# Pipelining the next layer's projection into the block-sum loop of the dense graph-convolution path (scalar, tensor and vector engines)

A Trainium2 kernel in raw Bass, reviewed for correctness before it was run.

## The reference

~~~python
import numpy as np
import jax
import jax.numpy as jnp
def _softmax(x, axis=-1):
    return jax.nn.softmax(x, axis=axis)
def _gelu(x):
    return jax.nn.gelu(x, approximate=True)
def _silu(x):
    return jax.nn.silu(x)
def _sigmoid(x):
    return jax.nn.sigmoid(x)
def _layernorm(x, axis=-1, eps=1e-05):
    m = jnp.mean(x, axis=axis, keepdims=True)
    v = jnp.var(x, axis=axis, keepdims=True)
    return (x - m) / jnp.sqrt(v + eps)
def _scatter_add(tgt, idx, src, axis=0):
    return tgt.at[idx].add(src)
def _segment_sum(src, seg, n):
    return jax.ops.segment_sum(src, seg, n)
kernel_name = 'mk_gnn_resnorm_d2_gnn_r8_679d80'
def setup_inputs(seed: int=0):
    np.random.seed(seed)
    _w = jnp.asarray
    def _rec_inputs():
        import jax
        import jax.numpy as jnp
        _gk = jax.random.key(seed)
        x = -0.0005121 + 1.001 * jax.random.normal(jax.random.fold_in(_gk, 1), (12500, 64), jnp.float32)
        src = jax.random.randint(jax.random.fold_in(_gk, 2), (400000,), 0, 12500, jnp.int32)
        dst = jax.random.randint(jax.random.fold_in(_gk, 3), (400000,), 0, 12500, jnp.int32)
        _o = jnp.argsort(dst, stable=True)
        src = src[_o]
        dst = dst[_o]
        return (x, src, dst)
    x, src, dst = _rec_inputs()
    def _L0_gnn_setup():
        import jax, jax.numpy as jnp
        import numpy as np
        N_NODES = 6250
        N_EDGES = 100000
        D_IN = 64
        D_HID = 128
        D_OUT = 64
        key = jax.random.key(seed)
        k0, k1, k2, k3 = jax.random.split(key, 4)
        x = jax.random.normal(k0, (N_NODES, D_IN), dtype=jnp.float32)
        edge_index = jax.random.randint(k1, (2, N_EDGES), 0, N_NODES, dtype=jnp.int32)
        W1 = jax.random.normal(k2, (2 * D_IN, D_HID), dtype=jnp.float32) * 0.05
        b1 = jnp.zeros((D_HID,), dtype=jnp.float32)
        W2 = jax.random.normal(k3, (D_HID, D_OUT), dtype=jnp.float32) * 0.05
        b2 = jnp.zeros((D_OUT,), dtype=jnp.float32)
        return {'x': x, 'edge_index': edge_index, 'W1': W1, 'b1': b1, 'W2': W2, 'b2': b2}
    _L0_gnn_all = _L0_gnn_setup()
    _L0_gnn_in = {k: v for k, v in _L0_gnn_all.items() if k in ('W1', 'b1', 'W2', 'b2')}
    del _L0_gnn_all
    def _L1_gnn_setup():
        import jax, jax.numpy as jnp
        import numpy as np
        N_NODES = 12500
        N_EDGES = 200000
        HIDDEN = 64
        def gcn_conv(x, edge_index, W, b):
            n = x.shape[0]
            h = x @ W
            loop = jnp.arange(n, dtype=edge_index.dtype)
            src = jnp.concatenate([edge_index[0], loop])
            dst = jnp.concatenate([edge_index[1], loop])
            deg = jax.ops.segment_sum(jnp.ones_like(dst, dtype=h.dtype), dst, num_segments=n)
            dinv = jnp.where(deg > 0, jax.lax.rsqrt(jnp.maximum(deg, 1e-12)), 0.0)
            norm = dinv[src] * dinv[dst]
            msg = h[src] * norm[:, None]
            out = jax.ops.segment_sum(msg, dst, num_segments=n)
            return out + b
        key = jax.random.key(seed)
        k = jax.random.split(key, 6)
        x = jax.random.normal(k[0], (N_NODES, HIDDEN), dtype=jnp.float32)
        edge_index = jax.random.randint(k[1], (2, N_EDGES), 0, N_NODES, dtype=jnp.int32)
        s = 1.0 / np.sqrt(HIDDEN)
        W1 = jax.random.normal(k[2], (HIDDEN, HIDDEN), dtype=jnp.float32) * s
        b1 = jnp.zeros((HIDDEN,), dtype=jnp.float32)
        W2 = jax.random.normal(k[3], (HIDDEN, HIDDEN), dtype=jnp.float32) * s
        b2 = jnp.zeros((HIDDEN,), dtype=jnp.float32)
        return {'x': x, 'edge_index': edge_index, 'W1': W1, 'b1': b1, 'W2': W2, 'b2': b2}
    _L1_gnn_all = _L1_gnn_setup()
    _L1_gnn_in = {k: v for k, v in _L1_gnn_all.items() if k in ('W1', 'b1', 'W2', 'b2')}
    del _L1_gnn_all
    return {'x': x, 'src': src, 'dst': dst, 'L0_gnn_W1': _L0_gnn_in['W1'], 'L0_gnn_b1': _L0_gnn_in['b1'], 'L0_gnn_W2': _L0_gnn_in['W2'], 'L0_gnn_b2': _L0_gnn_in['b2'], 'L1_gnn_W1': _L1_gnn_in['W1'], 'L1_gnn_b1': _L1_gnn_in['b1'], 'L1_gnn_W2': _L1_gnn_in['W2'], 'L1_gnn_b2': _L1_gnn_in['b2']}
def reference(x, src, dst, L0_gnn_W1, L0_gnn_b1, L0_gnn_W2, L0_gnn_b2, L1_gnn_W1, L1_gnn_b1, L1_gnn_W2, L1_gnn_b2):
    import jax
    import jax.numpy as jnp
    def _L0_gnn_ref(x, edge_index, W1, b1, W2, b2):
        import jax, jax.numpy as jnp
        import numpy as np
        N_NODES = 6250
        N_EDGES = 100000
        D_IN = 64
        D_HID = 128
        D_OUT = 64
        row, col = (edge_index[0], edge_index[1])
        x_row = x[row]
        x_col = x[col]
        h = jnp.concatenate([x_row, x_col - x_row], axis=1)
        h = jax.nn.relu(h @ W1 + b1)
        h = h @ W2 + b2
        out = jax.ops.segment_max(h, row, num_segments=x.shape[0])
        out = jnp.where(jnp.isfinite(out), out, jnp.zeros_like(out))
        return out
    def _L1_gnn_ref(x, edge_index, W1, b1, W2, b2):
        import jax, jax.numpy as jnp
        import numpy as np
        N_NODES = 12500
        N_EDGES = 200000
        HIDDEN = 64
        def gcn_conv(x, edge_index, W, b):
            n = x.shape[0]
            h = x @ W
            loop = jnp.arange(n, dtype=edge_index.dtype)
            src = jnp.concatenate([edge_index[0], loop])
            dst = jnp.concatenate([edge_index[1], loop])
            deg = jax.ops.segment_sum(jnp.ones_like(dst, dtype=h.dtype), dst, num_segments=n)
            dinv = jnp.where(deg > 0, jax.lax.rsqrt(jnp.maximum(deg, 1e-12)), 0.0)
            norm = dinv[src] * dinv[dst]
            msg = h[src] * norm[:, None]
            out = jax.ops.segment_sum(msg, dst, num_segments=n)
            return out + b
        h = gcn_conv(x, edge_index, W1, b1)
        h = jax.nn.relu(gcn_conv(h, edge_index, W1, b1))
        h = gcn_conv(h, edge_index, W2, b2)
        return jax.nn.log_softmax(h, axis=1)
    edge_index = jnp.stack([src, dst])
    x = _layernorm(x + _L0_gnn_ref(x, edge_index, L0_gnn_W1, L0_gnn_b1, L0_gnn_W2, L0_gnn_b2), axis=-1)
    x = _layernorm(x + _L1_gnn_ref(x, edge_index, L1_gnn_W1, L1_gnn_b1, L1_gnn_W2, L1_gnn_b2), axis=-1)
    return x
_drawn_inputs = setup_inputs
def setup_inputs(seed=0):
    import zlib
    import numpy as np
    out = dict(_drawn_inputs(seed))
    spreads = {'L0_gnn_b1': (0.0, 0.1),
     'L0_gnn_b2': (0.0, 0.1),
     'L1_gnn_b1': (0.0, 0.1),
     'L1_gnn_b2': (0.0, 0.1)}
    factors = {}
    for name, (base, spread) in spreads.items():
        noise = np.random.default_rng([zlib.crc32(name.encode()), seed]).standard_normal(out[name].shape)
        drawn = base * np.exp(spread * noise) if base else spread * noise
        out[name] = jnp.asarray(drawn.astype(out[name].dtype))
    for name, factor in factors.items():
        out[name] = (out[name] * factor).astype(out[name].dtype)
    return out
~~~

## The kernel before

This version passed the check below.

Parts that the change does not touch are left out, as marked.

~~~python
import concourse.bass as bass
from concourse import mybir
from contextlib import ExitStack
P = 128
N_NODES, CH, HID = 12500, 64, 128
N_EDGES = 400000
NBLK = -(-N_NODES // P)
LAST = N_NODES - (NBLK - 1) * P
NC = NBLK * CH
LOGW = 12
W = 1 << LOGW
SORTED = P * W
NODE_BITS = 14
LOW = (1 << NODE_BITS) - 1
REAL = 0x20000000
PAD = 0x30000000
TILES = 16
NCH = -(-N_EDGES // (P * TILES))
NCH += NCH % 2
NT = NCH * TILES
HALF = TILES // 2
GROUPS = TILES // 4
CREDIT = 8
BIG = 1.5e38
PAD_VALUE = 2.0 ** -31
EPS = 1e-5
DB = 256
NDB = NBLK * P // DB
BUCKETS = NBLK * NDB
BCOLS = -(-BUCKETS // P)
MOST = P
MOST_SAME = 16
SB = 7
SRC_GROUP = 14
PARTS = [9, 9] + [8] * 10
SPLIT = 2048.0
PAIRS = NBLK // 2
PPI = 7
SIGNS = 8
WINDOW_END = NBLK * P - P
def gnn(nc, x, src, dst, w1, b1, w2, b2, cw1, cb1, cw2, cb2, out):
    f32, bf16, i32, f16 = mybir.dt.float32, mybir.dt.bfloat16, mybir.dt.int32, mybir.dt.float16
    ALU, ACT, AX = mybir.AluOpType, mybir.ActivationFunctionType, mybir.AxisListType
    ctx = ExitStack()
    with ctx:
        def sb(name, shape, dt):
            return ctx.enter_context(nc.sbuf_tensor(name, shape, dt))
        def sem(name):
            return ctx.enter_context(nc.semaphore(name))
        def dram(name, shape, dt):
            return nc.dram_tensor(name, shape, dt, kind="Internal").ap()
# ... lines 52 to 65 left out
        X = sb("X", [P, NC], f32)
        NE = N_EDGES // P
        EX = sb("EX", [P, NC], f32)
        HP = sb("HP", [P, NC], f32)
        arena = sb("arena", [P, 2 * W], f32)
        keyb = [arena[:, 0:W], arena[:, W:2 * W]]
        TMP = arena[:, 0:NC]
        U = sb("U", [P, 15872], f32)
# ... lines 74 to 93 left out
        CT = max(PARTS) * SB * DB // 4
# ... lines 95 to 106 left out
        R = sb("R", [P, 2, 512], f32)
        S = sb("S", [CH, 2, 512], f32)
# ... lines 109 to 169 left out
        ps = ctx.enter_context(nc.psum_tensor("ps", [P, 8, 512], f32))
# ... lines 171 to 225 left out
        KEY_BUF = len(plan) % 2
        NTURN = len(turn_from)
        TURNS = [0, NTURN + 1, 2 * NTURN + 1]
        QCOLS = [NBLK, BCOLS, NBLK]
        QUERIED = [0, NBLK, NBLK + BCOLS]
        STEPS = PAIRS // PPI
        FUSED = NCH // NDB
        FGROUPS = FUSED * GROUPS
        PHASES = FGROUPS + 2
        BPAIRS = NBLK // 2
        EARLY_PAIRS = NDB // 2 - 2
# ... lines 237 to 240 left out
        by_tile = keyb[1 - KEY_BUF].rearrange("p (q f) -> p q f", q=P)
        def hold(eng, *waits):
            for signal, value in waits:
                eng.wait_ge(signal, value)
# ... lines 245 to 247 left out
        def _(sp):
# ... lines 249 to 258 left out
            for k, (w, b) in enumerate(((cw1, cb1), (cw1, cb1), (cw2, cb2))):
                for h in range(2):
                    sp.dma_start(w_cv[h * CH:(h + 1) * CH, k * P + h * CH:k * P + (h + 1) * CH], w).then_inc(ld_cw, 16)
                sp.dma_start(b_cv[:, k * CH:(k + 1) * CH], b.partition_broadcast(P)).then_inc(ld_cw, 16)
            def load_edges():
# ... lines 264 to 269 left out
            with sp.Fori(0, STEPS, 1) as k:
                for n, table in enumerate((A_v, B_v)):
                    sp.wait_ge(t_copied, k * 2 + (n + 1))
                    sp.dma_start(table[bass.ds(k, 1)].rearrange("o p c d -> (o p) c d"),
                                 HP[:, n * nA:(n + 1) * nA].rearrange("p (c d) -> p c d", d=HID)).then_inc(t_stored, 16)
            def sort_io(k):
                sp.wait_ge(heads_ready, k + 1)
# ... lines 277 to 315 left out
            store_early(NDB // 2, 0)
            sp.wait_ge(early_out[0], (NDB // 2 + 1) * 16)
            sp.sem_inc(early_free, 1)
            def pass_io(mask_row, chunks_before):
# ... lines 320 to 325 left out
                with sp.Fori(0, NCH // 2, 1) as i:
                    for k in range(2):
# ... lines 328 to 334 left out
                        sp.wait_ge(out_copied, g + (CREDIT + GROUPS))
                        sp.dma_start(rows[bass.ds(c, 1)].rearrange("o p n -> (o p) n"), outr[:, k, :]).then_inc(outd[k], 16)
                    sp.wait_ge(outd[1], (i * 2 + (chunks_before + 2)) * 8)
                    sp.sem_inc(out_free, 1)
# ... lines 339 to 352 left out
            with sp.Else():
                rows = d_rows.rearrange("(c p k) d -> c p (k d)", p=P, k=TILES)
                def load(c, k):
# ... lines 356 to 358 left out
                    sp.dma_start(loc[k], d_local[0, edges].partition_broadcast(P)).then_inc(win_in[k], 16)
                    sp.dma_start(window[k], d_a[bass.ds(first, P), :]).then_inc(win_in[k], 16)
                load(0, 0)
                load(1, 1)
                with sp.Fori(0, NDB, 1) as d:
                    stored_lots = 0
                    for n in range(FUSED):
# ... lines 366 to 376 left out
                        hold(sp, (out_copied, g + (CREDIT + GROUPS)))
                        sp.dma_start(rows[bass.ds(c, 1)].rearrange("o p n -> (o p) n"), outr[:, k, :]).then_inc(outd[k], 16)
                        for lot in range(stored_lots, share((n + 1) * GROUPS + 1).stop // 7):
                            hold(sp, (count_copied, d * BPAIRS + (lot * 7 + 7 + CREDIT)))
                            half = SRC_GROUP * DB // 2
                            sp.dma_start(d_count[bass.ds(d, 1), :, lot * half:(lot + 1) * half].rearrange("o p n -> (o p) n"),
                                         ctile_out[:, lot, :]).then_inc(c_out[lot], 16)
                            if lot:
                                sp.wait_ge(c_out[lot - 1], d * 16 + 16)
                                sp.sem_inc(count_free, 1)
                            stored_lots = lot + 1
# ... lines 388 to 394 left out
            with sp.If(general > 0):
# ... lines 396 to 398 left out
                with sp.Fori(0, 3, 1) as r:
                    sp.wait_ge(h_ready, r + 1)
                    sp.dma_start(d_h.rearrange("(c p) d -> p c d", p=P),
                                 HP[:, :].rearrange("p (c d) -> p c d", d=CH)).then_inc(h_out, 16)
                    pass_io(d_keep[0, :], (r + 1) * NCH)
            with sp.Else():
                sp.wait_ge(degrees_done, 1)
                NP = len(PARTS)
                with sp.Fori(0, 3, 1) as r, sp.Fori(0, NDB // SB, 1) as nb:
                    n = r * SB + nb
                    for a, width in enumerate(PARTS):
                        s0 = sum(PARTS[:a])
                        sp.wait_ge(ct_used, n * NP + (a - 2 + CREDIT))
                        row = d_count[bass.ds(nb * SB, SB), :, s0 * DB // 2:(s0 + width) * DB // 2]
                        sp.dma_start(ct_load[a % 3][:, 0:SB * width * DB // 2].rearrange("p (d n) -> p d n", d=SB),
                                     row.rearrange("d p n -> p d n")).then_inc(ct_in[a % 3], 16)
            sp.wait_ge(stored, 32)
        @block.gpsimd
        def _(pool):
# ... lines 418 to 420 left out
            nc.gpsimd.iota(qbi[:], [[P, BCOLS]], base=0, channel_multiplier=1).then_inc(made, 1)
            nc.gpsimd.iota(iota_i[:], [[1, DB]], base=0, channel_multiplier=0).then_inc(made, 1)
            for t, base, step in ((ident, 0, -1), (shift, 1, -1)):
                nc.gpsimd.affine_select(out=t[:], in_=t[:], compare_op=ALU.not_equal, fill=1.0, base=base,
# ... lines 425 to 431 left out
            def gather(dst, table, index, signal):
                nc.gpsimd.indirect_dma_start(dst, None, table, bass.IndirectOffsetOnAxis(ap=index, axis=0)).then_inc(signal, 16)
            def sub_head_rows(k):
                pool.wait_ge(rows1_chosen, k + 1)
# ... lines 436 to 442 left out
            def search_rows(k):
                sub_head_rows(k)
                key_row_rows(k)
            pool.wait_ge(t_stored, 32 * STEPS)
            sub_head_rows(0)
            def gather_early(i, k):
                lot = i * 2 + k
                pool.wait_ge(early_free, lot + (CREDIT - 1))
                cols = bass.ds(lot * (FUSED * TILES) + (FUSED - 1) * TILES, TILES)
                nc.gpsimd.tensor_copy(stg[:, k, 0:TILES], idx_lo[:, cols]).then_inc(early_staged, 1)
# ... lines 453 to 456 left out
            BEFORE = 2
# ... lines 458 to 480 left out
            nc.gpsimd.iota(EX[:, 0:BCOLS * P].bitcast(i32), [[1, BCOLS * P]], base=REAL >> 15,
                           channel_multiplier=0).then_inc(cols_made, 1)
            def pass_gather(chunks_before, lots, width, per):
                with pool.Fori(0, NCH // 2, 1) as i:
                    for k in range(2):
# ... lines 486 to 535 left out
        def _(act):
            act.wait_ge(ld_x, 32)
            nA = 2 * PPI * HID
            with act.Fori(0, STEPS, 1) as k:
                nc.scalar.copy(stage[:], X[:, bass.ds(k * (PPI * P), PPI * P)]).then_inc(staged, 1)
                act.wait_ge(t_turned, k + 1)
                nc.scalar.copy(stageT[:], psf[:, 0:PPI * P]).then_inc(t_evac, 1)
                for h in range(2):
                    act.wait_ge(t_proj, k * 2 + (h + 1))
                    nc.scalar.copy(HP[:, h * nA:(h + 1) * nA], psf[:, h * 2048:h * 2048 + nA]).then_inc(t_copied, 1)
                act.wait_ge(t_stored, k * 32 + 32)
            def odd_banks(k):
                for n in range(NTURN + (k != 1)):
                    for b in range(1, 8, 2):
                        act.wait_ge(turned, 8 * (TURNS[k] + n) + b + 1)
                        if n < NTURN:
                            dst_cols = keyb[1 - turn_from[n]][:, b * 512:(b + 1) * 512]
                            nc.scalar.copy(dst_cols, ps[:, b, :]).then_inc(odd_copied, 1)
                        else:
                            dst_cols = by_tile[:, :, 4 * b:4 * b + 4]
                            nc.scalar.copy(dst_cols, ps[:, b, :].rearrange("p (j q) -> p q j", j=4)).then_inc(odd_copied, 1)
            odd_banks(0)
            odd_banks(1)
            for h in range(2):
                act.wait_ge(b_turned, h + 1)
                half = BCOLS // 2 * P
                nc.scalar.copy(arena[:, h * half:(h + 1) * half], psf[:, 0:half]).then_inc(b_copied, 1)
            def copy_rows(c, k, g, before, bank):
                G = (before + c) * GROUPS + g
                act.wait_ge(o_ready, G + (CREDIT + 1))
                if g == 0:
                    act.wait_ge(out_free, before + c + (CREDIT - 1))
                nc.scalar.copy(outr[:, k, g * 4 * CH:(g + 1) * 4 * CH], ps[:, bank, 0:4 * CH]).then_inc(out_copied, 1)
            act.sem_inc(relu_done, CREDIT)
            act.sem_inc(out_copied, CREDIT)
            act.sem_inc(count_copied, CREDIT)
            def relu(c, g):
                G = c * GROUPS + g
# ... lines 574 to 576 left out
            def copy_counts(d, pairs):
                for m in pairs:
# ... lines 579 to 581 left out
                    nc.scalar.copy(ctile[:, m // 7, m % 7 * 512:(m % 7 + 1) * 512], ps[:, 5 + m % 2, :],
                                   saturate=False).then_inc(count_copied, 1)
            act.wait_ge(b_ready, 1)
            act.wait_ge(flag_ready, 1)
# ... lines 586 to 594 left out
            with act.Else():
                with act.Fori(0, NDB, 1) as d:
                    for f in range(PHASES):
                        if f < FGROUPS:
                            n, k, g = place(f)
                            relu(d * FUSED + n, g)
                        copy_counts(d, share(f)[0:2])
                        if f >= 2:
                            n, k, g = place(f - 2)
                            copy_rows(d * FUSED + n, k, g, 0, 4)
                        copy_counts(d, share(f)[2:])
            act.wait_ge(var_ready, 1)
            nc.scalar.activation(sd[:], mu[:], ACT.Sqrt).then_inc(rooted, 1)
            def copy_turned(r):
                with act.Fori(0, STEPS, 1) as k:
                    act.wait_ge(t_turned, r * STEPS + k + (STEPS + 1))
                    nc.scalar.copy(stageT[:], psf[:, 0:PPI * P]).then_inc(t_evac, 1)
            with act.If(general > 0):
                odd_banks(2)
                act.wait_ge(deg_ready, 1)
                nc.scalar.activation(dinv[:], e_deg[:], ACT.Sqrt).then_inc(rooted, 1)
                with act.Fori(0, 3, 1) as r:
                    copy_turned(r)
                    with act.Fori(0, NCH // 2, 1) as i:
                        for k in range(2):
                            for g in range(GROUPS):
                                copy_rows(i * 2 + k, k, g, (r + 1) * NCH, 4 + g % 2)
            with act.Else():
                act.wait_ge(deg_ready, 1)
                nc.scalar.activation(dinv[:], e_deg[:], ACT.Sqrt).then_inc(rooted, 1)
                with act.Fori(0, 3, 1) as r:
                    copy_turned(r)
                    with act.Fori(0, NDB // SB, 1) as n:
                        act.wait_ge(acc_ready, r * SB + n + 1)
                        nc.scalar.copy(sums, psf[:, 0:SB * DB]).then_inc(acc_copied, 1)
            act.wait_ge(shifted_down, 1)
            nc.scalar.activation(TMP, EX[:], ACT.Exp).then_inc(exped, 1)
            act.wait_ge(sum_ready, 1)
            nc.scalar.activation(mu[:], sd[:], ACT.Ln).then_inc(logged, 1)
            act.wait_ge(var_ready, 2)
            nc.scalar.activation(sd[:], mu[:], ACT.Sqrt).then_inc(rooted, 1)
            act.wait_ge(out_ready, 1)
            act.dma_start(out[0:(NBLK - 1) * P, :].rearrange("(c p) d -> p c d", p=P),
                          X[:, 0:(NBLK - 1) * CH].rearrange("p (c d) -> p c d", d=CH)).then_inc(stored, 16)
            act.dma_start(out[(NBLK - 1) * P:, :], X[0:LAST, (NBLK - 1) * CH:NC]).then_inc(stored, 16)
            act.wait_ge(stored, 32)
        @block.tensor
        def _(pe):
            pe.wait_ge(made, 9)
            pe.wait_ge(setup_done, 1)
            nA = 2 * PPI * HID
            with pe.Fori(0, STEPS, 1) as k:
                pe.wait_ge(staged, k + 1)
                for j in range(PPI):
                    last = nc.tensor.transpose(psf[:, j * P:(j + 1) * P], stage[:, j * P:(j + 1) * P], ident[:])
                last.then_inc(t_turned, 1)
                pe.wait_ge(t_evac, k + 1)
                for h in range(2):
                    for j in range(PPI):
                        o = psf[:, h * 2048 + j * 2 * P:h * 2048 + (j + 1) * 2 * P]
                        nc.tensor.matmul(o, ones1[:], b1r[:, h * 2 * P:(h + 1) * 2 * P], start=True, stop=False)
                        last = nc.tensor.matmul(o, stageT[:, j * P:(j + 1) * P], w_ab[:, h * 2 * P:(h + 1) * 2 * P],
                                                start=False, stop=True)
                    last.then_inc(t_proj, 1)
            pe.wait_ge(t_copied, 2 * STEPS)
            def turns(k):
                for n in range(NTURN + (k != 1)):
                    pe.wait_ge(turn_in, TURNS[k] + n + 1)
                    from_buf = keyb[turn_from[n] if n < NTURN else KEY_BUF]
                    for b in range(8):
                        for j in range(4):
# ... lines 666 to 670 left out
                nc.tensor.matmul(ps[:, 0, 0:n], shift[:], cle[:, 1:n + 1], start=True, stop=False)
                nc.tensor.matmul(ps[:, 0, 0:n], wrap[:], cle[:, 0:n], start=False, stop=True).then_inc(shifted, 1)
            turns(0)
            turns(1)
            pe.wait_ge(flag_in, 1)
            nc.tensor.matmul(ps[0:1, 1, 0:1], fl[:, 2:3], ones_c[:], start=True, stop=True).then_inc(flag_in, 1)
            for h in range(2):
                pe.wait_ge(b_shifted, h + 1)
# ... lines 679 to 688 left out
            def second_product(c, g):
                G = c * GROUPS + g
                pe.wait_ge(relu_done, G + (CREDIT + 1))
                pe.wait_ge(scan_done, G + (CREDIT - 1))
                nc.tensor.matmul(ps[0:CH, 2 + g % 2, :], w2s[:], R[:, g % 2, :], start=True, stop=True).then_inc(m_ready, 1)
            def rows_back(c, g, before, bank, banks):
                G = (before + c) * GROUPS + g
# ... lines 696 to 733 left out
            with pe.Else():
                nc.tensor.matmul(ps[:, 7, 0:NBLK], zrow[:], orow[:, 0:NBLK], start=True, stop=False)
                with pe.Fori(0, NDB, 1) as d:
                    for f in range(PHASES):
                        if f < FGROUPS:
                            n, k, g = place(f)
                            G = d * FGROUPS + f
# ... lines 741 to 751 left out
                            nc.tensor.matmul(ps[:, g % 2, :], window[k], one_a[g % 2],
                                             start=False, stop=True).then_inc(t_ready, 1)
                        count(d, share(f)[0:1])
                        if 0 <= f - 1 < FGROUPS:
# ... lines 756 to 761 left out
                        count(d, share(f)[2:])
                nc.tensor.matmul(ps[:, 7, 0:NBLK], zrow[:], orow[:, 0:NBLK], start=False, stop=True).then_inc(deg_summed, 1)
            pe.wait_ge(ld_cw, 144)
            def project(r):
                with pe.Fori(0, STEPS, 1) as k:
                    pe.wait_ge(h_staged, r * STEPS + k + 1)
                    for j in range(PPI):
                        last = nc.tensor.transpose(psf[:, j * P:(j + 1) * P], stage[:, j * P:(j + 1) * P], ident[:])
                    last.then_inc(t_turned, 1)
                    pe.wait_ge(t_evac, r * STEPS + k + (STEPS + 1))
                    for j in range(PPI):
                        last = nc.tensor.matmul(psf[:, 1024 + j * P:1024 + (j + 1) * P], stageT[:, j * P:(j + 1) * P],
                                                w_cv[:, bass.ds(r * P, P)], start=True, stop=True)
                    last.then_inc(t_proj, 1)
            with pe.If(general > 0):
                turns(2)
                pe.wait_ge(order_done, 3)
                with pe.Fori(0, 3, 1) as r:
                    project(r)
                    with pe.Fori(0, NCH // 2, 1) as i:
                        for k in range(2):
                            c = i * 2 + k
                            for g in range(GROUPS + 1):
                                if g in (0, GROUPS // 2):
                                    pe.wait_ge(gath_cv[k][g * 2 // GROUPS], (r * (NCH // 2) + i) * (16 * HALF) + 16 * HALF)
                                if g < GROUPS:
                                    G = ((r + 1) * NCH + c) * GROUPS + g
                                    hold(pe, (scan_done, G + (CREDIT - 1)))
                                    for t in range(4):
                                        a = k * TILES * CH + (4 * g + t) * CH
                                        last = nc.tensor.transpose(ps[0:CH, 2 + g % 2, t * P:(t + 1) * P],
                                                                   arena[:, a:a + CH], ident[:])
                                    last.then_inc(m_ready, 1)
                                if g >= 1:
                                    rows_back(c, g - 1, (r + 1) * NCH, 4 + (g - 1) % 2, 2)
            with pe.Else():
                pe.sem_inc(ct_used, CREDIT)
                BANKS = [(b * 512, min(512, SB * DB - b * 512)) for b in range(-(-SB * DB // 512))]
                with pe.Fori(0, 3, 1) as r:
                    project(r)
                    pe.wait_ge(top_ready, r + 1)
                    nc.tensor.transpose(ps[0:1, 4, 0:P], top[:], ident[:]).then_inc(top_row, 1)
                    pe.wait_ge(top_one, r + 1)
                    nc.tensor.matmul(ps[:, 4, 0:1], ones1[:], one1[:], start=True, stop=True).then_inc(top_all, 1)
                    hold(pe, (parts_ready, r + 1))
                    with pe.Fori(0, NDB // SB, 1) as n:
                        m = r * SB + n
                        for b, (c0, width) in enumerate(BANKS):
                            nc.tensor.matmul(ps[:, b, 0:width], zrow[:], orow[:, 0:width], start=True, stop=False)
                        for a, lot in enumerate(PARTS):
                            hold(pe, (ct_in[a % 3], m * (16 * len(PARTS) // 3) + 16 * (a // 3 + 1)))
                            cv = ct[a % 3][:, 0:SB * lot * DB].rearrange("p (d n) -> p d n", d=SB)
                            for s0 in range(lot):
                                for b, (c0, width) in enumerate(BANKS):
                                    dsts = cv[:, c0 // DB:(c0 + width) // DB, s0 * DB:(s0 + 1) * DB]
                                    last = nc.tensor.matmul(ps[:, b, 0:width].rearrange("p (d n) -> p d n", n=DB),
                                                            parts[:, sum(PARTS[:a]) + s0, :], dsts, start=False, stop=False)
                            last.then_inc(ct_used, 1)
                        for b, (c0, width) in enumerate(BANKS):
                            last = nc.tensor.matmul(ps[:, b, 0:width], zrow[:], orow[:, 0:width], start=False, stop=True)
                        last.then_inc(acc_ready, 1)
                        pe.wait_ge(acc_copied, m + 1)
                        hold(pe, (sb_done, m + CREDIT))
                        for c in range(SB * DB // P):
                            last = nc.tensor.matmul(psf[:, 2048 + c * CH:2048 + (c + 1) * CH], sums[:, c * P:(c + 1) * P],
                                                    join[:], start=True, stop=True)
                        last.then_inc(joined, 1)
        @block.vector
        def _(dve):
            def bc_in(t, n=CH):
                return t[:, :, None].to_broadcast([P, NBLK, n])
            def bc_out(t):
                return t[:, None, :].to_broadcast([P, NBLK, CH])
            def nodes(t):
                return t[:, :].rearrange("p (c d) -> p c d", d=CH)
            for t in (X[:, (NBLK - 1) * CH:NC], w_ab[:], w_cv[:], b1r[:], ident[:], shift[:], wrap[:], cle[:],
                      prevk[:], S[:], join[:], zrow[:], fl[:]):
                nc.vector.memset(t, 0.0)
            for t in (orow, ones_b, ones_c):
                nc.vector.memset(t[:], 1.0)
            nc.vector.memset(ones1[:], 1.0).then_inc(cleared, 1)
            nc.vector.memset(low_cv[:], -2.0 * BIG)
            nc.vector.memset(sgn[:], 1.0)
            dve.drain()
            nc.vector.memset(low_cv[:, 1:2], 0.0)
            dve.wait_ge(made, 9)
            nc.vector.tensor_scalar(qi[:], qi[:], NODE_BITS, REAL | LOW, ALU.logical_shift_left, ALU.bitwise_or)
            nc.vector.tensor_scalar(qbi[:], qbi[:], 15, REAL, ALU.logical_shift_left, ALU.bitwise_or)
            nc.vector.tensor_copy(iota_r[:], iota_i[:])
            nc.vector.tensor_copy(pcolf[:], pcol[:])
            for j in range(SIGNS - 1):
                nc.vector.tensor_scalar(bit[:, j:j + 1], pcol[:], j, 1, ALU.logical_shift_right, ALU.bitwise_and)
            dve.drain()
            nc.vector.tensor_scalar(sgn[:, 0:SIGNS - 1], bit[:, 0:SIGNS - 1], -2.0, 1.0, ALU.mult, ALU.add)
            dve.drain()
            nc.vector.tensor_copy(flip[:, 0:1], sgn[:, 0:1])
            nc.vector.tensor_tensor(flip[:, 1:SIGNS], sgn[:, 0:SIGNS - 1], sgn[:, 1:SIGNS], ALU.mult)
            dve.wait_ge(ld_w, 128)
            for h in range(2):
# ... lines 861 to 892 left out
            def bucket_keys():
# ... lines 894 to 910 left out
                dve.drain()
            def network(k, steps=range(len(plan))):
                turn = sum(kind == "turn" for kind, L, d in plan[:steps[0]])
                for n in steps:
# ... lines 915 to 928 left out
            def segments(k):
# ... lines 930 to 940 left out
                if k == 0:
# ... lines 942 to 953 left out
                    nc.vector.tensor_scalar(fl[:, 3:4], fl[:, 3:4], float(P - 1), None, ALU.is_gt)
                nc.vector.tensor_scalar(pen[:, :], keep[:, :], 2 * BIG, -BIG, ALU.mult, ALU.add).then_inc(masks_ready, 1)
                for b in range(0, 8, 2):
                    dve.wait_ge(turned, 8 * (TURNS[k] + NTURN) + b + 1)
# ... lines 958 to 962 left out
            def search(k, queries, op, stages=range(3)):
# ... lines 964 to 967 left out
                rows = HP[:, 0:n * CH].rearrange("p (c d) -> p c d", d=CH)
                def bc(width):
                    return queries[:, :, None].to_broadcast([P, n, width])
                if 0 in stages:
# ... lines 972 to 989 left out
                if 2 in stages:
# ... lines 991 to 995 left out
                    nc.vector.scalar_tensor_tensor(cle[:, 1:n + 1], r1[:, 0:n], float(CH), sd[:, 0:n],
                                                   ALU.mult, ALU.add).then_inc(counts_ready, 1)
                dve.drain()
            def ends(k):
# ... lines 1000 to 1054 left out
            dve.drain()
            nc.vector.tensor_scalar(i2[:, 0:BCOLS], i1[:, 0:BCOLS], 1.0, None, ALU.add).then_inc(starts_ready, 1)
            H = BCOLS // 2
            for h in range(2):
# ... lines 1059 to 1077 left out
            NBC = BCOLS * P
            turned_keys, nums = arena[:, 0:NBC].bitcast(i32), HP[:, 0:NBC].bitcast(i32)
            nc.vector.tensor_scalar(nums, turned_keys, 8, P - 1, ALU.logical_shift_right, ALU.bitwise_and)
            dve.drain()
            dve.wait_ge(early_free, NDB + CREDIT)
            nc.vector.tensor_copy(vS, nums)
            dve.drain()
# ... lines 1085 to 1092 left out
            dve.drain()
            nc.vector.tensor_scalar(vD, HP[:, 0:NBC], -1.0, None, ALU.add).then_inc(b_ready, 1)
            dve.drain().then_inc(order_done, 1)
            def scan(G, k, g, op0, op1):
# ... lines 1097 to 1108 left out
            def layer_norm(t, n):
# ... lines 1110 to 1119 left out
                dve.drain()
                nc.vector.tensor_scalar(mu[:], sd[:], 1.0 / CH, EPS, ALU.mult, ALU.add).then_inc(var_ready, 1)
                dve.wait_ge(rooted, n)
                nc.vector.reciprocal(mu[:], sd[:])
# ... lines 1124 to 1137 left out
            with dve.Else():
# ... lines 1139 to 1158 left out
                nc.vector.tensor_copy(deg[:], ps[:, 7, 0:NBLK])
                dve.wait_ge(count_free, NDB * 7 + CREDIT)
            dve.wait_ge(g_end, 16 * NBLK)
            nc.vector.tensor_tensor(nodes(EX), nodes(EX), bc_out(b2b), ALU.add)
# ... lines 1163 to 1179 left out
            def inverse_roots(degrees):
                nc.vector.tensor_scalar(e_deg[:], degrees[:], 1.0, 1e-12, ALU.add, ALU.max).then_inc(deg_ready, 1)
                dve.wait_ge(rooted, 2)
                nc.vector.reciprocal(dinv[:], dinv[:])
                dve.drain()
            def project(r):
                with dve.Fori(0, STEPS, 1) as k:
                    nc.vector.tensor_copy(stage[:], EX[:, bass.ds(k * (PPI * P), PPI * P)]).then_inc(h_staged, 1)
                    dve.wait_ge(t_proj, r * STEPS + k + (2 * STEPS + 1))
                    nc.vector.tensor_tensor(HP[:, bass.ds(k * (PPI * P), PPI * P)].rearrange("p (c d) -> p c d", d=CH),
                                            psf[:, 1024:1024 + PPI * P].rearrange("p (c d) -> p c d", d=CH),
                                            dinv[:, bass.ds(k * n2, n2)][:, :, None].to_broadcast([P, n2, CH]),
                                            ALU.mult)
                    dve.drain()
            def out_of(r, t, tv, n, inv):
                nc.vector.tensor_tensor(tv, tv, inv, ALU.mult)
                dve.drain()
                nc.vector.tensor_tensor(tv, tv, b_cv[:, bass.ds(r * CH, CH)][:, None, :].to_broadcast([P, n, CH]), ALU.add)
                dve.drain()
                nc.vector.tensor_scalar(t, t, low_cv[:, bass.ds(r, 1)], None, ALU.max)
                dve.drain()
            with dve.If(general > 0):
                dve.drain().then_inc(ex_free, 1)
                pair_keys(2, e_dst, e_src)
                network(2)
                segments(2)
                search(2, q, ALU.is_le)
                ends(2)
                nc.vector.tensor_copy(EX[:], X[:])
                inverse_roots(cnt)
                with dve.Fori(0, 3, 1) as r:
                    project(r)
                    dve.drain().then_inc(h_ready, 1)
                    scans((r + 1) * NCH, ALU.mult, ALU.add)
                    dve.wait_ge(g_end, r * (16 * NBLK) + 32 * NBLK)
                    nc.vector.tensor_tensor(nodes(EX), nodes(EX), bc_in(some), ALU.mult)
                    dve.drain()
                    nc.vector.tensor_tensor(EX[:], EX[:], HP[:], ALU.add)
                    dve.drain()
                    out_of(r, EX[:], nodes(EX), NBLK, bc_in(dinv))
            with dve.Else():
                inverse_roots(deg)
                dve.sem_inc(sb_done, CREDIT)
                dve.drain().then_inc(degrees_done, 1)
                with dve.Fori(0, 3, 1) as r:
                    project(r)
                    nc.vector.tensor_reduce(top[:], HP[:], AX.X, ALU.max, apply_absolute_value=True).then_inc(top_ready, 1)
                    dve.wait_ge(top_row, r + 1)
                    nc.vector.tensor_reduce(one1[:], ps[0:1, 4, 0:P], AX.X, ALU.max).then_inc(top_one, 1)
                    dve.wait_ge(top_all, r + 1)
                    nc.vector.tensor_scalar(top[:], ps[:, 4, 0:1], 2.0 ** -100, None, ALU.max)
                    dve.drain()
                    nc.vector.tensor_scalar(expo[:], top[:].bitcast(i32), 0x7F800000, None, ALU.bitwise_and)
                    dve.drain()
                    nc.vector.tensor_scalar(scale[:].bitcast(i32), expo[:], -1.0, float((2 * 127 + 13) << 23), ALU.mult, ALU.add)
                    nc.vector.tensor_scalar(unscale[:].bitcast(i32), expo[:], float(-(13 << 23)), None, ALU.add)
                    dve.drain()
                    nc.vector.tensor_scalar(EX[:], HP[:], scale[:], None, ALU.mult)
                    dve.drain()
                    nc.vector.tensor_copy(parts[:, :, 0:CH], nodes(EX))
                    dve.drain()
                    nc.vector.tensor_tensor(nodes(EX), nodes(EX), parts[:, :, 0:CH], ALU.subtract)
                    dve.drain()
                    nc.vector.tensor_scalar(parts[:, :, CH:P], nodes(EX), SPLIT, None, ALU.mult).then_inc(parts_ready, 1)
                    dve.drain()
                    with dve.Fori(0, NDB // SB, 1) as n:
                        dve.wait_ge(joined, r * SB + n + 1)
                        wide = SB * DB // P
                        o = EX[:, bass.ds(n * (wide * CH), wide * CH)]
                        ov = o.rearrange("p (c d) -> p c d", d=CH)
                        nc.vector.scalar_tensor_tensor(o, psf[:, 2048:2048 + wide * CH], unscale[:],
                                                       HP[:, bass.ds(n * (wide * CH), wide * CH)], ALU.mult,
                                                       ALU.add).then_inc(sb_done, 1)
                        dve.drain()
                        out_of(r, o, ov, wide, dinv[:, bass.ds(n * wide, wide)][:, :, None].to_broadcast([P, wide, CH]))
            nc.vector.tensor_reduce(mu[:], nodes(EX), AX.X, ALU.max)
            dve.drain()
            nc.vector.tensor_tensor(nodes(EX), nodes(EX), bc_in(mu), ALU.subtract).then_inc(shifted_down, 1)
            dve.wait_ge(exped, 1)
            nc.vector.tensor_reduce(sd[:], nodes(TMP), AX.X, ALU.add).then_inc(sum_ready, 1)
            dve.wait_ge(logged, 1)
            nc.vector.tensor_tensor(nodes(EX), nodes(EX), bc_in(mu), ALU.subtract)
            dve.drain()
            nc.vector.tensor_tensor(X[:], X[:], EX[:], ALU.add)
            dve.drain()
            layer_norm(X, 3).then_inc(out_ready, 1)
_INS = ['x', 'src', 'dst', 'L0_gnn_W1', 'L0_gnn_b1', 'L0_gnn_W2', 'L0_gnn_b2',
        'L1_gnn_W1', 'L1_gnn_b1', 'L1_gnn_W2', 'L1_gnn_b2']
_OUTS = [((N_NODES, CH), 'float32')]
def kernel(**inputs):
    import numpy as _np
    import concourse.bacc as _bacc
    from concourse import mybir as _mybir
    from concourse.bass_utils import run_bass_kernel_spmd as _run
    nc = _bacc.Bacc("TRN2", target_bir_lowering=False, num_devices=1)
    arrays, args = {}, []
    for name in _INS:
        a = _np.ascontiguousarray(inputs[name])
        arrays[f"in_{name}_dram"] = a
        args.append(nc.dram_tensor(f"in_{name}_dram", a.shape, _mybir.dt.from_np(a.dtype), kind="ExternalInput").ap())
    for i, (shape, dtype) in enumerate(_OUTS):
        dt = _mybir.dt.from_np(_np.dtype(dtype))
        args.append(nc.dram_tensor(f"out_{i}_dram", shape, dt, kind="ExternalOutput").ap())
    gnn(nc, *args)
    r = _run(nc, [arrays], core_ids=[0])
    return r.results[0]["out_0_dram"]
~~~

## The change

In the dense path, each of the three convolution rounds used to project all node features first and then run seven block sums. The change projects only round 0 up front. After that, each finished block of output is transposed and multiplied by the next round's weights while the tensor engine accumulates the following block. PSUM columns from 3072 hold the overlapped transposes and products, so the accumulators in banks 0 to 3 and the join results in banks 4 and 5 stay untouched.

~~~diff
--- before.py
+++ after.py
@@ -621,13 +621,23 @@
                                 copy_rows(i * 2 + k, k, g, (r + 1) * NCH, 4 + g % 2)
             with act.Else():
                 act.wait_ge(deg_ready, 1)
                 nc.scalar.activation(dinv[:], e_deg[:], ACT.Sqrt).then_inc(rooted, 1)
-                with act.Fori(0, 3, 1) as r:
-                    copy_turned(r)
-                    with act.Fori(0, NDB // SB, 1) as n:
-                        act.wait_ge(acc_ready, r * SB + n + 1)
-                        nc.scalar.copy(sums, psf[:, 0:SB * DB]).then_inc(acc_copied, 1)
+                def copy_sums(r, n):
+                    act.wait_ge(acc_ready, r * SB + n + 1)
+                    nc.scalar.copy(sums, psf[:, 0:SB * DB]).then_inc(acc_copied, 1)
+                def copy_turned_next(r, n):
+                    act.wait_ge(t_turned, r * STEPS + n + (2 * STEPS + 1))
+                    nc.scalar.copy(stageT[:], psf[:, 3072:3072 + PPI * P]).then_inc(t_evac, 1)
+                copy_turned(0)
+                with act.Fori(0, 2, 1) as r:
+                    copy_sums(r, 0)
+                    with act.Fori(1, NDB // SB, 1) as n:
+                        copy_turned_next(r, n - 1)
+                        copy_sums(r, n)
+                    copy_turned_next(r, NDB // SB - 1)
+                with act.Fori(0, NDB // SB, 1) as n:
+                    copy_sums(2, n)
             act.wait_ge(shifted_down, 1)
             nc.scalar.activation(TMP, EX[:], ACT.Exp).then_inc(exped, 1)
             act.wait_ge(sum_ready, 1)
             nc.scalar.activation(mu[:], sd[:], ACT.Ln).then_inc(logged, 1)
@@ -796,37 +806,67 @@
                                     rows_back(c, g - 1, (r + 1) * NCH, 4 + (g - 1) % 2, 2)
             with pe.Else():
                 pe.sem_inc(ct_used, CREDIT)
                 BANKS = [(b * 512, min(512, SB * DB - b * 512)) for b in range(-(-SB * DB // 512))]
-                with pe.Fori(0, 3, 1) as r:
-                    project(r)
+                def spread_top(r):
                     pe.wait_ge(top_ready, r + 1)
                     nc.tensor.transpose(ps[0:1, 4, 0:P], top[:], ident[:]).then_inc(top_row, 1)
                     pe.wait_ge(top_one, r + 1)
                     nc.tensor.matmul(ps[:, 4, 0:1], ones1[:], one1[:], start=True, stop=True).then_inc(top_all, 1)
                     hold(pe, (parts_ready, r + 1))
-                    with pe.Fori(0, NDB // SB, 1) as n:
-                        m = r * SB + n
-                        for b, (c0, width) in enumerate(BANKS):
-                            nc.tensor.matmul(ps[:, b, 0:width], zrow[:], orow[:, 0:width], start=True, stop=False)
-                        for a, lot in enumerate(PARTS):
-                            hold(pe, (ct_in[a % 3], m * (16 * len(PARTS) // 3) + 16 * (a // 3 + 1)))
-                            cv = ct[a % 3][:, 0:SB * lot * DB].rearrange("p (d n) -> p d n", d=SB)
-                            for s0 in range(lot):
-                                for b, (c0, width) in enumerate(BANKS):
-                                    dsts = cv[:, c0 // DB:(c0 + width) // DB, s0 * DB:(s0 + 1) * DB]
-                                    last = nc.tensor.matmul(ps[:, b, 0:width].rearrange("p (d n) -> p d n", n=DB),
-                                                            parts[:, sum(PARTS[:a]) + s0, :], dsts, start=False, stop=False)
-                            last.then_inc(ct_used, 1)
-                        for b, (c0, width) in enumerate(BANKS):
-                            last = nc.tensor.matmul(ps[:, b, 0:width], zrow[:], orow[:, 0:width], start=False, stop=True)
-                        last.then_inc(acc_ready, 1)
-                        pe.wait_ge(acc_copied, m + 1)
-                        hold(pe, (sb_done, m + CREDIT))
-                        for c in range(SB * DB // P):
-                            last = nc.tensor.matmul(psf[:, 2048 + c * CH:2048 + (c + 1) * CH], sums[:, c * P:(c + 1) * P],
-                                                    join[:], start=True, stop=True)
-                        last.then_inc(joined, 1)
+                def turn_next(r, n):
+                    hold(pe, (h_staged, r * STEPS + n + (STEPS + 1)))
+                    for j in range(PPI):
+                        last = nc.tensor.transpose(psf[:, 3072 + j * P:3072 + (j + 1) * P], stage[:, j * P:(j + 1) * P],
+                                                   ident[:])
+                    last.then_inc(t_turned, 1)
+                def project_next(r, n):
+                    hold(pe, (t_evac, r * STEPS + n + (2 * STEPS + 1)))
+                    for j in range(PPI):
+                        last = nc.tensor.matmul(psf[:, 3072 + j * P:3072 + (j + 1) * P], stageT[:, j * P:(j + 1) * P],
+                                                w_cv[:, bass.ds(r * P + P, P)], start=True, stop=True)
+                    last.then_inc(t_proj, 1)
+                def sum_block(r, n, also):
+                    m = r * SB + n
+                    for b, (c0, width) in enumerate(BANKS):
+                        nc.tensor.matmul(ps[:, b, 0:width], zrow[:], orow[:, 0:width], start=True, stop=False)
+                    for a, lot in enumerate(PARTS):
+                        if also and a == 3:
+                            turn_next(r, n - 1)
+                        if also and a == 6:
+                            project_next(r, n - 1)
+                        counts_here = m * (16 * len(PARTS) // 3) + 16 * (a // 3 + 1)
+                        if isinstance(m, int):
+                            pe.wait_ge(ct_in[a % 3], counts_here)
+                        else:
+                            hold(pe, (ct_in[a % 3], counts_here))
+                        cv = ct[a % 3][:, 0:SB * lot * DB].rearrange("p (d n) -> p d n", d=SB)
+                        for s0 in range(lot):
+                            for b, (c0, width) in enumerate(BANKS):
+                                dsts = cv[:, c0 // DB:(c0 + width) // DB, s0 * DB:(s0 + 1) * DB]
+                                last = nc.tensor.matmul(ps[:, b, 0:width].rearrange("p (d n) -> p d n", n=DB),
+                                                        parts[:, sum(PARTS[:a]) + s0, :], dsts, start=False, stop=False)
+                        last.then_inc(ct_used, 1)
+                    for b, (c0, width) in enumerate(BANKS):
+                        last = nc.tensor.matmul(ps[:, b, 0:width], zrow[:], orow[:, 0:width], start=False, stop=True)
+                    last.then_inc(acc_ready, 1)
+                    pe.wait_ge(acc_copied, m + 1)
+                    hold(pe, (sb_done, m + CREDIT))
+                    for c in range(SB * DB // P):
+                        last = nc.tensor.matmul(psf[:, 2048 + c * CH:2048 + (c + 1) * CH], sums[:, c * P:(c + 1) * P],
+                                                join[:], start=True, stop=True)
+                    last.then_inc(joined, 1)
+                project(0)
+                with pe.Fori(0, 2, 1) as r:
+                    spread_top(r)
+                    sum_block(r, 0, False)
+                    with pe.Fori(1, NDB // SB, 1) as n:
+                        sum_block(r, n, True)
+                    turn_next(r, NDB // SB - 1)
+                    project_next(r, NDB // SB - 1)
+                spread_top(2)
+                with pe.Fori(0, NDB // SB, 1) as n:
+                    sum_block(2, n, False)
         @block.vector
         def _(dve):
             def bc_in(t, n=CH):
                 return t[:, :, None].to_broadcast([P, NBLK, n])
@@ -1220,10 +1260,10 @@
             with dve.Else():
                 inverse_roots(deg)
                 dve.sem_inc(sb_done, CREDIT)
                 dve.drain().then_inc(degrees_done, 1)
-                with dve.Fori(0, 3, 1) as r:
-                    project(r)
+                wide = SB * DB // P
+                def split():
                     nc.vector.tensor_reduce(top[:], HP[:], AX.X, ALU.max, apply_absolute_value=True).then_inc(top_ready, 1)
                     dve.wait_ge(top_row, r + 1)
                     nc.vector.tensor_reduce(one1[:], ps[0:1, 4, 0:P], AX.X, ALU.max).then_inc(top_one, 1)
                     dve.wait_ge(top_all, r + 1)
@@ -1241,18 +1281,38 @@
                     nc.vector.tensor_tensor(nodes(EX), nodes(EX), parts[:, :, 0:CH], ALU.subtract)
                     dve.drain()
                     nc.vector.tensor_scalar(parts[:, :, CH:P], nodes(EX), SPLIT, None, ALU.mult).then_inc(parts_ready, 1)
                     dve.drain()
+                def features(n):
+                    return slice_of(EX, n), slice_of(HP, n)
+                def slice_of(t, n):
+                    return t[:, bass.ds(n * (wide * CH), wide * CH)]
+                def epilogue(r, n):
+                    dve.wait_ge(joined, r * SB + n + 1)
+                    o, own = features(n)
+                    nc.vector.scalar_tensor_tensor(o, psf[:, 2048:2048 + wide * CH], unscale[:], own, ALU.mult,
+                                                   ALU.add).then_inc(sb_done, 1)
+                    dve.drain()
+                    out_of(r, o, o.rearrange("p (c d) -> p c d", d=CH), wide,
+                           dinv[:, bass.ds(n * wide, wide)][:, :, None].to_broadcast([P, wide, CH]))
+                def project_next(r, n):
+                    o, own = features(n)
+                    nc.vector.tensor_copy(stage[:], o).then_inc(h_staged, 1)
+                    dve.wait_ge(t_proj, r * STEPS + n + (3 * STEPS + 1))
+                    nc.vector.tensor_tensor(own.rearrange("p (c d) -> p c d", d=CH),
+                                            psf[:, 3072:3072 + PPI * P].rearrange("p (c d) -> p c d", d=CH),
+                                            dinv[:, bass.ds(n * wide, wide)][:, :, None].to_broadcast([P, wide, CH]),
+                                            ALU.mult)
+                    dve.drain()
+                project(0)
+                with dve.Fori(0, 2, 1) as r:
+                    split()
                     with dve.Fori(0, NDB // SB, 1) as n:
-                        dve.wait_ge(joined, r * SB + n + 1)
-                        wide = SB * DB // P
-                        o = EX[:, bass.ds(n * (wide * CH), wide * CH)]
-                        ov = o.rearrange("p (c d) -> p c d", d=CH)
-                        nc.vector.scalar_tensor_tensor(o, psf[:, 2048:2048 + wide * CH], unscale[:],
-                                                       HP[:, bass.ds(n * (wide * CH), wide * CH)], ALU.mult,
-                                                       ALU.add).then_inc(sb_done, 1)
-                        dve.drain()
-                        out_of(r, o, ov, wide, dinv[:, bass.ds(n * wide, wide)][:, :, None].to_broadcast([P, wide, CH]))
+                        epilogue(r, n)
+                        project_next(r, n)
+                split()
+                with dve.Fori(0, NDB // SB, 1) as n:
+                    epilogue(2, n)
             nc.vector.tensor_reduce(mu[:], nodes(EX), AX.X, ALU.max)
             dve.drain()
             nc.vector.tensor_tensor(nodes(EX), nodes(EX), bc_in(mu), ALU.subtract).then_inc(shifted_down, 1)
             dve.wait_ge(exped, 1)
~~~

## The check

The check is the build for the chip, then a run in the instruction-level simulator with its race detector on. The run must end, and the outputs must be finite and agree with the reference within bounds. The ways it can end:

A. it passes
B. a data race: two accesses to the same memory (SBUF, PSUM or DRAM) that nothing orders, a PSUM bank conflict among them
C. a semaphore race: a wait that different increments can meet, or an increment or clear that is not ordered with a wait and can change what the wait sees
D. deadlock or hang: instructions wait on each other for ever, whether the build finds the cycle, the simulator stops, or the run times out
E. NaN or inf turns up in an output or on the way
F. wrong values: finite, but they differ from the reference by more than the check allows
G. a read of memory that was never written or still holds another tile's data, or an access out of bounds
H. the build refuses the kernel: no space, an operand or instruction that the hardware rules do not allow, or a check of the builder such as low-precision accumulation
I. the chip stops the program with an error

## The review, before the run

**Constants.** NBLK is 98, NDB 49, SB 7, STEPS 7, NDB // SB 7 and PPI 7. `wide * CH` is 14·64 = 896, which equals `PPI * P`. One output block is therefore exactly one projection step.

**PSUM.**
- Accumulators use columns 0..1791, banks 0–3.
- Joins use 2048..2943, banks 4–5.
- The new area is 3072..3967, banks 6–7, and no 128-column piece crosses a bank.
- Bank 7's degree sums are copied to `deg` before the rounds begin.
- A `start=True` in banks 6–7 cannot clear the open groups in banks 0–3.

**Semaphore counts.**
- `t_turned`: 7 from setup and 7 from `project(0)`. The next wait, `r * STEPS + n + (2 * STEPS + 1)`, starts at 15 and ends at 28, matching 14 more increments.
- `t_evac`: the same numbers.
- `h_staged`: 7 from `project(0)`. Waits run 8..21.
- `t_proj`: 14 from setup and 7 from `project(0)`. Waits start at `3 * STEPS + 1` = 22 and end at 35.
- `joined`, `acc_ready`, `acc_copied`, `sb_done`, `ct_in` and `ct_used` keep their 21-block numbering. The sync engine's load loop is unchanged and sees the same order.

**Progress.** In block n, PE waits at part 3 for `h_staged` of block n−1. DVE raises it after `joined` of n−1, which PE has already passed. ACT runs `copy_turned_next(r, n - 1)` before `copy_sums(r, n)`, matching PE's order. The seventh turn and projection sit after the inner loop on both engines. There is no cycle.

**Reuse.**
- `stage` is rewritten only after DVE's `t_proj` wait, which follows PE's reads.
- `stageT` is rewritten after the next `t_turned`, which follows the earlier product on PE.
- DVE's read of banks 6–7 is drained before the next `h_staged`, so the next transpose is ordered behind it.
- `own` (the HP slice) is read in `epilogue`, then overwritten in `project_next` after drains. Later blocks read other slices.
- `parts` is rewritten only after the last `joined` of the round.
- The declarations of `sums`, `stage` and `stageT` are hidden. Even if `sums` shared storage with either of the other two, these waits would order the accesses. Sharing with `parts` would be wrong but looks unlikely.

**Indices and numerics.** `w_cv[:, bass.ds(r * P + P, P)]` selects rounds 1 and 2. Round 2 passes the integer 2 to the bias and floor slices. The arithmetic per node is unchanged.

**Least trusted place.** `def split():` takes no round, yet its body waits on `dve.wait_ge(top_row, r + 1)` and `dve.wait_ge(top_all, r + 1)`. The last `split()` is called after `with dve.Fori(0, 2, 1) as r:` has closed, so it uses that finished loop's value. Both waits need 3 there.
- If the value is still the induction register, it holds 2 on exit. The waits are 3 and everything is right.
- If it is a copy taken in the body, or a cached `r + 1`, the waits are 2. Both semaphores already stand at 2 from round 1. DVE would read `ps[0:1, 4, 0:P]` while PE's `spread_top(2)` transposes into it, which is a data race on bank 4.
- If the register was freed and reused, a wait could be too large and hang. A builder that scopes loop values could also refuse the use.

PE and ACT do not share this weakness, because `spread_top(2)`, `copy_sums(2, n)` and `sum_block(2, n, False)` pass the round explicitly. No line shown settles which reading holds. A bottom-tested loop that leaves its end value in the register is slightly the most likely, and nothing else found is wrong.

Chances: A 0.44, B 0.28, C 0.03, D 0.09, E 0.01, F 0.03, G 0.02, H 0.09, I 0.01.

Forecast: A.

## The result

The version failed with a data race.

~~~text
RaceCondition: Single-core race (core 0)
WRITE(top) without proper synchronization with prior op WRITE(top) which is DVE instruction #12620, but this WRITE is only synchronized with DVE instructions through #12619.
Prior Instruction I-14850 : DVE TensorReduce out=[dt.float32@top_set:[[1, 128], [1, 1]]] in=[dt.float32@HP_set:[[6272, 128], [1, 6272]]] op=AluOpType.max axis=AxisListType.X apply_absolute_value=True  update:S[partition_maxima]++1
Current Instruction I-14856 : DVE TensorScalarPtr wait:S[maximum_spread]>=R[DVE_tmp_14851] out=[dt.float32@top_set:[[1, 128], [1, 1]]] in=[dt.float32@ps_set+2048:[[4096, 128], [1, 1]], 0.0000000000000000000000000000007888609052210118] op0=AluOpType.max reverse0=False op1=AluOpType.bypass reverse1=False apply_transpose=False is_tensor_scalar_addr=False is_scalar_tensor_tensor=False is_tensor_tensor_scan=False negate_second_output=False 
~~~

## The repair

A later version passed the same check. Against the failing version:

~~~diff
--- before.py
+++ after.py
@@ -1256,19 +1256,19 @@
                     dve.drain()
                     nc.vector.tensor_tensor(EX[:], EX[:], HP[:], ALU.add)
                     dve.drain()
                     out_of(r, EX[:], nodes(EX), NBLK, bc_in(dinv))
             with dve.Else():
                 inverse_roots(deg)
                 dve.sem_inc(sb_done, CREDIT)
                 dve.drain().then_inc(degrees_done, 1)
                 wide = SB * DB // P
-                def split():
+                def split(r):
                     nc.vector.tensor_reduce(top[:], HP[:], AX.X, ALU.max, apply_absolute_value=True).then_inc(top_ready, 1)
                     dve.wait_ge(top_row, r + 1)
                     nc.vector.tensor_reduce(one1[:], ps[0:1, 4, 0:P], AX.X, ALU.max).then_inc(top_one, 1)
                     dve.wait_ge(top_all, r + 1)
                     nc.vector.tensor_scalar(top[:], ps[:, 4, 0:1], 2.0 ** -100, None, ALU.max)
                     dve.drain()
                     nc.vector.tensor_scalar(expo[:], top[:].bitcast(i32), 0x7F800000, None, ALU.bitwise_and)
                     dve.drain()
                     nc.vector.tensor_scalar(scale[:].bitcast(i32), expo[:], -1.0, float((2 * 127 + 13) << 23), ALU.mult, ALU.add)
@@ -1299,23 +1299,23 @@
                     nc.vector.tensor_copy(stage[:], o).then_inc(h_staged, 1)
                     dve.wait_ge(t_proj, r * STEPS + n + (3 * STEPS + 1))
                     nc.vector.tensor_tensor(own.rearrange("p (c d) -> p c d", d=CH),
                                             psf[:, 3072:3072 + PPI * P].rearrange("p (c d) -> p c d", d=CH),
                                             dinv[:, bass.ds(n * wide, wide)][:, :, None].to_broadcast([P, wide, CH]),
                                             ALU.mult)
                     dve.drain()
                 project(0)
                 with dve.Fori(0, 2, 1) as r:
-                    split()
+                    split(r)
                     with dve.Fori(0, NDB // SB, 1) as n:
                         epilogue(r, n)
                         project_next(r, n)
-                split()
+                split(2)
                 with dve.Fori(0, NDB // SB, 1) as n:
                     epilogue(2, n)
             nc.vector.tensor_reduce(mu[:], nodes(EX), AX.X, ALU.max)
             dve.drain()
             nc.vector.tensor_tensor(nodes(EX), nodes(EX), bc_in(mu), ALU.subtract).then_inc(shifted_down, 1)
             dve.wait_ge(exped, 1)
             nc.vector.tensor_reduce(sd[:], nodes(TMP), AX.X, ALU.add).then_inc(sum_ready, 1)
             dve.wait_ge(logged, 1)
             nc.vector.tensor_tensor(nodes(EX), nodes(EX), bc_in(mu), ALU.subtract)
~~~

## Why

**Where the message points.** Both instructions belong to `split()`. The prior one is the `tensor_reduce(top[:], HP[:], AX.X, ALU.max, apply_absolute_value=True)`, which increments `top_ready` (printed as `partition_maxima`). The current one is `nc.vector.tensor_scalar(top[:], ps[:, 4, 0:1], 2.0 ** -100, None, ALU.max)`. Its input offset 2048 is bank 4 times 512 columns, and its constant is 2.0 ** -100. It carries the wait `S[maximum_spread]>=R[DVE_tmp_14851]`, which is `dve.wait_ge(top_all, r + 1)`.

**How the two writes are normally ordered.** No drain stands between them. The order comes only through PE:
- DVE's reduce raises `top_ready`.
- PE waits for `top_ready`, transposes `top` and raises `top_row`.
- DVE waits for `top_row`, reduces the row into `one1` and raises `top_one`.
- PE waits for `top_one`, runs the `ones1`/`one1` matmul and raises `top_all`.
- DVE waits for `top_all` and rewrites `top`.

Each semaphore rises once per round. The chain holds only if the waits demand the current round's increment: 1, 2 and 3 for the three rounds.

**The fault.** `def split():` takes no round. Its `r` is the enclosing function's variable, bound by `with dve.Fori(0, 2, 1) as r:`. Inside that loop, `r + 1` is 1 and then 2, which is right. The last call stands after the loop as a bare `split()`, and there the waits must demand 3.

After round 1, `top_row` and `top_all` both stand at 2. A demand of 2 or less is met by old increments. DVE can then pass both waits without PE having seen the third maximum. The wait on `top_all` therefore proves nothing about the new reduce, number 12620. DVE is known complete only through 12619, consistent with the drain at the end of `project_next`.

Had the register held 3, the `top_all` wait would have implied the whole chain, and this message could not arise. The number this wait demanded was therefore below 3.

**More harm behind the same waits.** Until PE's transpose lands, bank 4 holds round 1's last join results, because `psf[:, 2048 + c * CH:2048 + (c + 1) * CH]` begins there. DVE could take its maximum from those, and could rewrite `top` while PE is still transposing it. The checker stopped before reporting any of this (not run).

**The repair.** `def split(r):` makes the round a parameter. `split(2)` makes both waits in the last call demand 3, so the chain through PE orders the two writes. This cures the fault: the wait once more stands for the data it guards. It adds no fence merely to satisfy the checker.

`split(r)` inside the loop passes the same value the closure already supplied. It is needed for the new signature but changes no wait. Since the repair touches nothing else, the fault lies in the call after the loop. The PSUM layout, the `stage`/`stageT` reuse and the counts of `t_turned`, `t_evac`, `h_staged` and `t_proj` are unchanged in the version that passed.

**Not settled.** The evidence does not show the exact value in `DVE_tmp_14851`. It could be the last trip's 1 plus 1, or something smaller from another use of the register. How the builder lowers the loop variable after the loop closes is not shown either.

## On a chip

It would very likely do harm: the message shows the wait on `top_all` met by an old count, and the wait on `top_row` uses the same `r + 1`, so the scale for the last round could be taken from leftover join results in bank 4 instead of the new maximum. The Trainium skill's page "PSUM — Partial Sum Buffer" adds that a VectorE read and a TensorE write in one bank and quadrant at the same time raise a collision error and can return wrong data. No chip run is shown.

## The review in hindsight

The review found the cause. It named `def split():`, the bare call after the loop, the needed value 3, and the fact that a wait of 2 would pass on old increments. It gave a data race 0.28 and still chose A.

The step that went wrong is "A bottom-tested loop that leaves its end value in the register is slightly the most likely". The loop's exit value was assumed, although the same review said "No line shown settles which reading holds". Of the three readings it listed, plus the refusal by the builder, only one passes, and its own chances for failure added up to 0.56. The code did show that the bare call was a slip: PE and ACT pass the last round as a literal in `spread_top(2)` and `copy_sums(2, n)`, and DVE does so in `epilogue(2, n)`. Of the helpers that use the round after the loops, only `split()` was not given one.

It placed the expected race in bank 4. The checker stopped first at the two writes of `top` on DVE itself, because that chain through PE was also their only order.

## What to carry to other kernels

When a loop's last trip is peeled off, check every helper called after the loop for a loop variable it takes from the enclosing scope, and pass the round as a parameter. A semaphore threshold left at an earlier round's value does not hang: old increments meet it and the wait does not order the current round's work. Two writes on one engine whose only order is a round trip through another engine lose that order with the stale wait. Work out each wait's required number for the peeled trip and confirm that the code supplies it.
